# A change to a kernel

A Trainium2 kernel in raw Bass. Each change is traced through the code before it is run; then its result is given, and at the end why.

## The inputs

The reference program's inputs, by name, type and shape:

~~~text
L0_attn_x: float32 [4, 2048, 256]
L0_attn_Wqkv: float32 [768, 256]
L0_attn_bqkv: float32 [768]
L0_attn_Wpre: float32 [16, 16]
L0_attn_Wpost: float32 [16, 16]
L0_attn_Wout: float32 [256, 256]
L0_attn_bout: float32 [256]
L0_ffn_ln_gamma: float32 [256]
L0_ffn_ln_beta: float32 [256]
L0_ffn_mu: float32 [256, 16, 16]
L0_ffn_scale: float32 [1]
L0_ffn_w1: float32 [16, 256, 64]
L0_ffn_b1: float32 [16, 64]
L0_ffn_w2: float32 [16, 64, 256]
L0_ffn_b2: float32 [16, 256]
~~~

## The kernel

This version passes the check below. Parts that the changes do not touch are left out, as marked.

~~~python
from contextlib import ExitStack
import concourse.bass as bass
from concourse import mybir
import numpy as np
F32 = mybir.dt.float32
F32R = mybir.dt.float32r
F16 = mybir.dt.float16
I32 = mybir.dt.int32
ALU = mybir.AluOpType
ACT = mybir.ActivationFunctionType
X = mybir.AxisListType.X
P = 128
B, N, DIM = 4, 2048, 256
H, HD = 16, 16
HALF = HD // 2
KT = DIM // P
QI = P // H
TI = 16
NIT = N // (TI * QI)
TG = 8
GI = TG * QI
JT = N // P
NC = 4
CW = N // NC
JC = JT // NC
GQ = H // 4
E, S, HID = 16, 16, 64
ES = E * S
EP = E // 2
PSCALE = 4096.0
LN_EPS = 1e-5
NORM_EPS2 = 1e-24
MAGIC = 1597463007.0
LOW = -3.0e38
NEWTON = 3
PE_SLOT = dict(y=2, turn_u=11, logits=12, turn_c=15)
ACT_SLOT = dict(turn_u=11, weigh=13, turn_c=15)
DVE_MID = dict(residual=3, norm1=5, norm2=7, squares=8, unit=10, keep=13, combine=14)
DVE_END = dict(stats1=3, stats2=5, shift=7, colmax=13)
POOL_SLOT = dict(bias=2, root1=9, root2=11, root3=14)
def seq_layer(nc, x, xT, wqk, wv, bqk, bv, wpre, wpost, imask, wout, bout, gamma, beta, mu, scale,
              w1, b1, w2, b2, cos_t, sin_t, ident_d, out):
    ctx = ExitStack()
    with ctx:
        def sb(name, shape, dt=F32):
            return ctx.enter_context(nc.sbuf_tensor(name, shape, dt))
        def sem(name):
            return ctx.enter_context(nc.semaphore(name))
        d_x1 = nc.dram_tensor("d_x1", (B, NIT, P, DIM), F32).ap()
        d_xn = nc.dram_tensor("d_xn", (B, NIT, P, DIM), F32).ap()
        d_lg = nc.dram_tensor("d_lg", (B, NIT, P, ES), F32).ap()
        d_ct = nc.dram_tensor("d_ct", (B, NIT, P, KT, P), F32).ap()
        big = sb("big", [P, JT * H * GI])
        PT = big[:, :].rearrange("p (j g i) -> p j g i", j=JT, g=H)
        KH = sb("KH", [P, KT, N], F32R)
        KL = sb("KL", [P, KT, N], F32R)
        V = sb("V", [P, JT, DIM])
        Q = sb("Q", [P, KT, N])
        AH = sb("AH", [P, TG, KT, P], F32R)
        AL = sb("AL", [P, TG, KT, P], F32R)
        at = sb("at", [P, KT, P])
        pr = sb("pr", [P, 2, N])
        ph = sb("ph", [P, 2, N], F16)
        pl = sb("pl", [P, 2, N], F16)
        rh = sb("rh", [P, P], F16)
        rl = sb("rl", [P, P], F16)
# ... lines 67 to 77 left out
        scale_s = sb("scale_s", [P, 1])
        mu_s = sb("mu_s", [P, KT, ES])
        ident = sb("ident", [P, P])
        ones = sb("ones", [P, P])
# ... lines 82 to 87 left out
        ot = sb("ot", [P, GQ, P])
        xr = sb("xr", [P, DIM])
        xb = sb("xb", [P, DIM])
        t1 = sb("t1", [P, DIM])
# ... lines 92 to 94 left out
        xuT = sb("xuT", [P, KT, P])
        lg = sb("lg", [P, ES])
        ew = sb("ew", [P, ES])
        cT = sb("cT", [P, KT, P])
        colmax = sb("colmax", [P, ES])
        st = sb("st", [P, 6])
        mv = sb("mv", [P, 2])
        va = sb("va", [P, JT])
        ya = sb("ya", [P, JT])
        za = sb("za", [P, JT])
        ia = sb("ia", [P, JT], I32)
        nrm = sb("nrm", [P, 1])
        es_ = sb("es_", [P, 1])
        er = sb("er", [P, 1])
        mv2 = sb("mv2", [P, JT, 2])
        sts = sb("sts", [P, JT, 6])
        tt = sb("tt", [P, 1])
        o = 0
        def part(n):
            nonlocal o
            v = big[:, o:o + n]
            o += n
            return v
        cos_s, sin_s = part(N), part(N)
        wqk_s = part(KT * 4 * P).rearrange("p (k f) -> p k f", k=KT)
        wv_s = part(KT * DIM).rearrange("p (k f) -> p k f", k=KT)
        xT_s = [part(KT * CW).rearrange("p (k n) -> p k n", k=KT) for _ in range(2)]
        raw = [part(4 * CW).rearrange("p (o n) -> p o n", o=4) for _ in range(2)]
        ta, tb, tc, td, kr0, kr1 = [part(CW) for _ in range(6)]
        o = 0
        XN = part(JT * (DIM + 1)).rearrange("p (r d) -> p r d", r=JT)
        LG = part(JT * ES).rearrange("p (r e) -> p r e", r=JT)
        MB = part(ES)
        si = part(KT * DIM).rearrange("p (k d) -> p k d", k=KT)
        siT = part(KT * ES).rearrange("p (k e) -> p k e", k=KT)
        dg = part(KT * P).rearrange("p (k e) -> p k e", k=KT)
        SO = part(KT * DIM).rearrange("p (k d) -> p k d", k=KT)
        HB = part(EP * S).rearrange("p (a s) -> p a s", a=EP)
        HDg = part(EP * 2 * S).rearrange("p (a s) -> p a s", a=EP)
        Qf = Q[:, :, :].rearrange("p k n -> p (k n)")
        w1_s = Qf[:, 0:KT * E * HID].rearrange("p (k e h) -> p k e h", k=KT, e=E)
        w2_s = Qf[:, KT * E * HID:KT * E * HID + EP * DIM].rearrange("p (a d) -> p a d", a=EP)
        b2_s = pr[:, 0, 0:KT * DIM].rearrange("p (k d) -> p k d", k=KT)
        b1_s = pr[:, 0, KT * DIM:KT * DIM + EP]
        cm = pr[:, 0, KT * DIM + EP:KT * DIM + EP + KT]
        rslot = pr[:, 0, KT * DIM + EP + KT:KT * DIM + EP + 2 * KT]
        X1 = V
        psS = ctx.enter_context(nc.psum_tensor("psS", [P, NC, CW], F32))
        psP = ctx.enter_context(nc.psum_tensor("psP", [P, 2, CW], F32))
        psO = ctx.enter_context(nc.psum_tensor("psO", [P, CW], F32))
        psM = ctx.enter_context(nc.psum_tensor("psM", [P, CW], F32))
        s_const = sem("s_const")
        s_setup = sem("s_setup")
        s_carry = sem("s_carry")
        s_gone = sem("s_gone")
        s_w = sem("s_w")
        s_xT = [sem("s_xT0"), sem("s_xT1")]
        s_qk = sem("s_qk")
        s_raw = sem("s_raw")
        s_v = sem("s_v")
        s_vc = sem("s_vc")
        s_rk = sem("s_rk")
        s_kh = sem("s_kh")
        s_rq = sem("s_rq")
        s_A = sem("s_A")
        s_S = sem("s_S")
        s_mx = sem("s_mx")
# ... lines 162 to 167 left out
        s_evA = sem("s_evA")
        s_F = sem("s_F")
        s_oc = sem("s_oc")
        s_xr = sem("s_xr")
        s_xb = sem("s_xb")
        s_y = sem("s_y")
        s_dv = sem("s_dv")
        s_nw = sem("s_nw")
        s_t1 = sem("s_t1")
        s_seed = sem("s_seed")
        s_root = sem("s_root")
# ... lines 179 to 188 left out
        s_CT = sem("s_CT")
        s_CTc = sem("s_CTc")
        s_st = sem("s_st")
        s_ld = sem("s_ld")
        s_ldc = sem("s_ldc")
        s_mp = sem("s_mp")
        s_md = sem("s_md")
        s_ma = sem("s_ma")
        s_out = sem("s_out")
        FROM_ONE = [s_A, s_rs, s_pl, s_D, s_F, s_y, s_mx, s_exp, s_ph,
                    s_evD, s_evA, s_oc, s_CTc, s_t1, s_xb, s_st, s_nw]
        block = ctx.enter_context(nc.Block())
        CONSTS = [(wpre_s[:, :], wpre), (wpost_s[:, :], wpost), (imask_s[:, :], imask), (bqk_s[:, :], bqk),
                  (bv_s[:, :], bv), (wout_s[:, :, :], wout), (bout_s[:, :], bout),
                  (gamma_s[:, :], gamma), (beta_s[:, :], beta), (scale_s[:, :], scale),
                  (mu_s[:, :, :], mu), (ident[:, :], ident_d)]
        def apart(e):
            e.sem_inc(s_carry, 1)
        def barrier(e, k):
            e.drain().then_inc(s_gone, 1)
            e.wait_ge(s_gone, 5 * k)
            apart(e)
        MEET = 3
        MP_MAXT, MP_MB, MP_SLOTS = 1, 2, 3
        MP_SIT, MP_H, MP_SO = 4, 5, 6
        MP = 6 + JT
        MD_CM, MD_DG = 1, 2
        MD_MB = 3
        MD_SUB = 4
        MD_REC, MD_SI, MD_SIT, MD_HB, MD_HZ, MD_SO = 9, 10, 11, 12, 13, 14
        MD_ROW = MD_SO
        MD_OUT = MD_ROW + 2 * JT + 1 + 3 + 4 * NEWTON
        MD = MD_OUT + 4
        MA = 6
        @block.sync
        def _(sp):
            for dst, src in CONSTS:
                sp.dma_start(dst, src).then_inc(s_const, 16)
            barrier(sp, 1)
            with sp.Fori(0, B) as b:
                sp.dma_start(wqk_s, wqk).then_inc(s_w, 16)
                sp.dma_start(wv_s, wv).then_inc(s_w, 16)
                sp.dma_start(cos_s, cos_t).then_inc(s_w, 16)
                sp.dma_start(sin_s, sin_t).then_inc(s_w, 16)
                for c in range(NC):
                    if c >= 2:
                        sp.wait_ge(s_v, b * (NC * 2) + 2 * (c - 1))
                    sp.dma_start(xT_s[c % 2], xT[b][:, :, c * CW:(c + 1) * CW]).then_inc(s_xT[c % 2], 16)
                barrier(sp, b * MEET + 2)
                def row_stores(r):
                    R = b * NIT + r
                    sp.wait_ge(s_t1, R + 1)
                    sp.wait_ge(s_xb, R + 1)
                    sp.dma_start(xr[:, :], x[b][r]).then_inc(s_xr, 16)
                    sp.wait_ge(s_x1, R + 1)
                    sp.dma_start(d_x1[b][r], x1[:, :]).then_inc(s_st, 16)
                    sp.wait_ge(s_xn, R + 1)
                    sp.dma_start(d_xn[b][r], xn[:, :]).then_inc(s_st, 16)
                    sp.wait_ge(s_Lc, R + 1)
                    sp.dma_start(d_lg[b][r], lg[:, :]).then_inc(s_st, 16)
                    sp.wait_ge(s_CTc, R + 1 + 1)
                    sp.dma_start(d_ct[b][r], cT[:, :, :]).then_inc(s_st, 16)
                with sp.Fori(0, NIT) as r:
                    row_stores(r)
                sp.wait_ge(s_st, (b + 1) * (64 * NIT) + 1)
                apart(sp)
                barrier(sp, b * MEET + 3)
                sp.dma_start(LG, d_lg[b].rearrange("r p e -> p r e")).then_inc(s_ld, 16)
                sp.dma_start(XN[:, :, 0:DIM], d_xn[b].rearrange("r p d -> p r d")).then_inc(s_ld, 16)
                sp.dma_start(w1_s, w1).then_inc(s_ld, 16)
                sp.dma_start(w2_s, w2).then_inc(s_ld, 16)
                sp.dma_start(b1_s, b1).then_inc(s_ld, 16)
                sp.dma_start(b2_s, b2).then_inc(s_ld, 16)
                sp.dma_start(X1[:, :, :], d_x1[b].rearrange("r p d -> p r d")).then_inc(s_ld, 16)
                sp.wait_ge(s_mp, b * MP + MP_SLOTS)
                sp.dma_start(LG, d_ct[b].rearrange("r p k n -> p r (k n)")).then_inc(s_ldc, 16)
                for q in range(4):
                    sp.wait_ge(s_md, b * MD + MD_OUT + q + 1)
                    sp.dma_start(out[b][4 * q:4 * q + 4].rearrange("r p d -> p r d"),
                                 X1[:, 4 * q:4 * q + 4, :]).then_inc(s_out, 16)
                sp.wait_ge(s_out, (b + 1) * 64)
                apart(sp)
                barrier(sp, b * MEET + 4)
        @block.gpsimd
        def _(g):
            for s_ in FROM_ONE:
                g.sem_inc(s_, 1)
            g.memset(ones[:, :], 1.0).then_inc(s_setup, 1)
            barrier(g, 1)
            with g.Fori(0, B) as b:
                for c in range(NC):
                    n = slice(c * CW, (c + 1) * CW)
                    g.wait_ge(s_w, b * 64 + 64)
                    g.wait_ge(s_raw, b * (4 * NC) + 4 * c + 2)
                    q0, q1 = raw[c % 2][:, 0, :], raw[c % 2][:, 1, :]
                    base = b * (6 * NC) + 6 * c
                    if c >= 1:
                        g.wait_ge(s_rq, base)
                    g.tensor_tensor(tc, q0, cos_s[:, n], ALU.mult).then_inc(s_rq, 1)
                    g.tensor_tensor(td, q1, sin_s[:, n], ALU.mult).then_inc(s_rq, 1)
                    g.wait_ge(s_rq, base + 2)
                    g.tensor_tensor(Q[:, 0, n], tc, td, ALU.subtract).then_inc(s_rq, 1)
                    g.wait_ge(s_rq, base + 3)
                    g.tensor_tensor(tc, q0, sin_s[:, n], ALU.mult).then_inc(s_rq, 1)
                    g.tensor_tensor(td, q1, cos_s[:, n], ALU.mult).then_inc(s_rq, 1)
                    g.wait_ge(s_rq, base + 5)
                    g.tensor_tensor(Q[:, 1, n], tc, td, ALU.add).then_inc(s_rq, 1)
                barrier(g, b * MEET + 2)
                def premix(it, t, fresh):
                    T = (b * NIT + it) * TI + t
                    if not fresh:
                        g.wait_ge(s_S, T * NC - (TG - 1) * NC)
                    g.wait_ge(s_A, T * 3 + 1)
                    k = t % TG
                    i0 = it * (TI * QI) + t * QI
                    v = at[:, :, :].rearrange("p k (g i) -> p k g i", g=H)
                    g.tensor_tensor(v, Q[:, :, bass.ds(i0, QI)].unsqueeze(2).broadcast_to([P, KT, H, QI]),
                                    wpre_q[:, :].unsqueeze(1).unsqueeze(3).broadcast_to([P, KT, H, QI]),
                                    ALU.mult).then_inc(s_A, 1)
                    g.wait_ge(s_A, T * 3 + 1 + 1)
                    apart(g)
                    g.tensor_copy(AH[:, k, :, :], at[:, :, :]).then_inc(s_A, 1)
                    g.wait_ge(s_A, T * 3 + 2 + 1)
                    g.tensor_tensor(AL[:, k, :, :], at[:, :, :], AH[:, k, :, :].bitcast(F32),
                                    ALU.subtract).then_inc(s_A, 1)
                def add_bias(r):
                    R = b * NIT + r
                    g.wait_ge(s_xr, R * 16 + 16)
                    g.wait_ge(s_t1, R + 1)
                    g.tensor_tensor(xb[:, :], xr[:, :], bout_s[:, :], ALU.add).then_inc(s_xb, 1)
                def newton(r, k):
                    R = b * NIT + r
                    NW = 4 * NEWTON * 3
# ... lines 322 to 324 left out
                    for m in range(NEWTON):
# ... lines 326 to 328 left out
                        for op in ops:
                            g.wait_ge(s_nw, R * NW + n + 1)
                            apart(g)
                            op().then_inc(s_nw, 1)
                            n += 1
# ... lines 334 to 336 left out
                    g.wait_ge(s_nw, R * NW + n + 1)
                    apart(g)
                    if k < 2:
                        g.tensor_copy(z, y).then_inc(s_root, 1)
                    else:
                        g.tensor_tensor(z, y, scale_s[:, :], ALU.mult).then_inc(s_root, 1)
                WORK = {POOL_SLOT["bias"]: add_bias, POOL_SLOT["root1"]: lambda r: newton(r, 0),
                        POOL_SLOT["root2"]: lambda r: newton(r, 1),
                        POOL_SLOT["root3"]: lambda r: newton(r, 2)}
                for t in range(TI):
                    premix(0, t, t < TG)
                with g.Fori(1, NIT) as it:
                    for t in range(TI):
                        premix(it, t, False)
                        if t in WORK:
                            WORK[t](it - 1)
                for t in sorted(WORK):
                    WORK[t](NIT - 1)
                barrier(g, b * MEET + 3)
                barrier(g, b * MEET + 4)
        @block.scalar
        def _(a):
            barrier(a, 1)
            with a.Fori(0, B) as b:
                for c in range(NC):
                    for f in range(4):
                        a.wait_ge(s_qk, b * (4 * NC) + 4 * c + f + 1)
                        if c >= 2:
                            a.wait_ge(s_rq, b * (6 * NC) + 6 * (c - 1))
                            a.wait_ge(s_rk, b * (8 * NC) + 8 * (c - 1))
                        a.activation(raw[c % 2][:, f, :], psS[:, f, :], ACT.Identity,
                                     bias=bqk_s[:, f:f + 1]).then_inc(s_raw, 1)
                    for k, kr in enumerate((kr0, kr1)):
                        a.wait_ge(s_rk, b * (8 * NC) + 8 * c + 3 + 3 * k)
                        a.activation(KH[:, k, c * CW:(c + 1) * CW], kr, ACT.Copy).then_inc(s_kh, 1)
                barrier(a, b * MEET + 2)
                def exps(T, t, c, early):
                    cs = slice(c * CW, (c + 1) * CW)
                    if c == 0:
                        a.wait_ge(s_mx, T * 5 + 5 + 1)
                        a.wait_ge(s_rs, T * 3 + 1)
                        if not early:
                            a.wait_ge(s_pl, (T - 1) * 2 + 1)
                    a.activation(pr[:, t % 2, cs], psS[:, c, :], ACT.Exp, bias=nmax[:, 0:1], scale=1.0,
                                 accum_out=sums[:, c:c + 1]).then_inc(s_exp, 1)
                def evac(T, t, c, Gd):
                    a.wait_ge(s_D, T * NC + c + 1 + 1)
                    if t % TG == 0:
                        a.wait_ge(s_F, Gd + 1)
                    i0 = (t % TG) * QI
                    a.activation(PT[:, c * JC:(c + 1) * JC, :, i0:i0 + QI],
                                 psP[:, 1, :].rearrange("p (j g i) -> p j g i", j=JC, g=H),
                                 ACT.Copy).then_inc(s_evA, 1)
                def highs(T, t, early):
                    a.wait_ge(s_rs, T * 3 + 3 + 1)
                    if not early:
                        a.wait_ge(s_D, (T - 1) * NC + 1)
                    for h in range(2):
                        hs = slice(h * N // 2, (h + 1) * N // 2)
                        a.activation(ph[:, t % 2, hs], pr[:, t % 2, hs], ACT.Copy, scale=rs[:, 0:1]).then_inc(s_ph, 1)
                def out_copy(Gd, half, R):
                    a.wait_ge(s_F, Gd + 1 + 1)
                    a.wait_ge(s_y, R + 1)
                    a.activation(ot[:, :, half * GI:(half + 1) * GI],
                                 psO[:, 0:GQ * GI].rearrange("p (q i) -> p q i", q=GQ),
                                 ACT.Copy, scale=1.0 / PSCALE).then_inc(s_oc, 1)
                def turn(r):
                    R = b * NIT + r
                    a.wait_ge(s_xuT, R + 1)
                    a.activation(xuT[:, :, :], psM[:, 0:DIM].rearrange("p (k n) -> p k n", k=KT),
                                 ACT.Copy).then_inc(s_xuTc, 1)
                def weigh(r):
                    R = b * NIT + r
                    a.wait_ge(s_nrm, R + 1)
                    a.activation(ew[:, :], lg[:, :], ACT.Exp, bias=nrm[:, 0:1], scale=1.0,
                                 accum_out=es_[:, 0:1]).then_inc(s_E, 1)
                def store_c(r):
                    R = b * NIT + r
                    a.wait_ge(s_CT, R + 1)
                    a.activation(cT[:, :, :], psM[:, 0:ES].rearrange("p (k n) -> p k n", k=KT),
                                 ACT.Copy).then_inc(s_CTc, 1)
                WORK = {ACT_SLOT["turn_u"]: turn, ACT_SLOT["weigh"]: weigh, ACT_SLOT["turn_c"]: store_c}
                def slot(it, t, first):
                    T = (b * NIT + it) * TI + t
# ... lines 421 to 460 left out
        def _(v):
# ... lines 462 to 476 left out
            v.wait_ge(s_setup, 8)
            v.tensor_scalar(mv_, psM[:, 0:ES], NORM_EPS2, None, ALU.max).then_inc(s_setup, 1)
            n = 9
            def link(ins):
                nonlocal n
                ins.then_inc(s_setup, 1)
                n += 1
                v.wait_ge(s_setup, n)
# ... lines 485 to 494 left out
            with v.Fori(0, B) as b:
                v.memset(colmax[:, :], LOW).then_inc(s_dv, 1)
                for c in range(NC):
                    n_ = slice(c * CW, (c + 1) * CW)
                    v.wait_ge(s_w, b * 64 + 64)
                    for h in range(2):
                        v.wait_ge(s_v, b * (2 * NC) + 2 * c + h + 1)
# ... lines 502 to 508 left out
                    if c >= 1:
                        v.wait_ge(s_rk, base)
                    v.tensor_tensor(ta, k0, cos_s[:, n_], ALU.mult).then_inc(s_rk, 1)
                    v.tensor_tensor(tb, k1, sin_s[:, n_], ALU.mult).then_inc(s_rk, 1)
                    v.wait_ge(s_rk, base + 2)
                    v.tensor_tensor(kr0, ta, tb, ALU.subtract).then_inc(s_rk, 1)
                    v.wait_ge(s_rk, base + 3)
                    v.tensor_tensor(ta, k0, sin_s[:, n_], ALU.mult).then_inc(s_rk, 1)
                    v.tensor_tensor(tb, k1, cos_s[:, n_], ALU.mult).then_inc(s_rk, 1)
                    v.wait_ge(s_rk, base + 5)
                    v.tensor_tensor(kr1, ta, tb, ALU.add).then_inc(s_rk, 1)
# ... lines 520 to 525 left out
                def chunk_max(T, c):
                    v.wait_ge(s_S, T * NC + c + 1)
                    if c == 0:
                        v.wait_ge(s_mx, T * 5 + 1)
                    v.tensor_reduce(mx[:, c:c + 1], psS[:, c, :], X, ALU.max).then_inc(s_mx, 1)
                def tile_max(T):
                    v.wait_ge(s_mx, T * 5 + 4 + 1)
                    v.wait_ge(s_exp, T * NC + 1)
                    v.tensor_reduce(nmax[:, 0:1], mx[:, :], X, ALU.max, negate=True).then_inc(s_mx, 1)
                def evac(T, t, c, Gd):
                    v.wait_ge(s_D, T * NC + c + 1 + 1)
                    if t % TG == 0:
                        v.wait_ge(s_F, Gd + 1)
                    i0 = (t % TG) * QI
                    v.tensor_copy(PT[:, c * JC:(c + 1) * JC, :, i0:i0 + QI],
                                  psP[:, c % 2, :].rearrange("p (j g i) -> p j g i", j=JC, g=H))\
                        .then_inc(s_evD, 1)
                def recip(T):
                    v.wait_ge(s_exp, T * NC + NC + 1)
                    v.wait_ge(s_ph, T * 2 + 1)
                    v.wait_ge(s_pl, T * 2 + 1)
                    v.tensor_reduce(tot[:, 0:1], sums[:, :], X, ALU.add).then_inc(s_rs, 1)
                    v.wait_ge(s_rs, T * 3 + 1 + 1)
                    v.reciprocal(rec[:, 0:1], tot[:, 0:1]).then_inc(s_rs, 1)
                    v.wait_ge(s_rs, T * 3 + 2 + 1)
                    v.tensor_scalar(rs[:, 0:1], rec[:, 0:1], PSCALE, None, ALU.mult).then_inc(s_rs, 1)
                def low(T, t, h, early):
                    hs = slice(h * N // 2, (h + 1) * N // 2)
                    v.wait_ge(s_ph, T * 2 + h + 1 + 1)
                    if h == 0:
                        v.wait_ge(s_rs, T * 3 + 3 + 1)
                        if not early:
                            v.wait_ge(s_D, (T - 1) * NC + 1)
                    v.scalar_tensor_tensor(out=pl[:, t % 2, hs], in0=pr[:, t % 2, hs], scalar=rs[:, 0:1],
                                           in1=ph[:, t % 2, hs], op0=ALU.mult, op1=ALU.subtract)\
                        .then_inc(s_pl, 1)
                DV = 15
                cnt = [0]
                def chain(R, ins):
                    ins.then_inc(s_dv, 1)
                    cnt[0] += 1
                    v.wait_ge(s_dv, R * DV + cnt[0] + b + 1)
                    apart(v)
                def seed(R, src, low, op):
                    chain(R, v.tensor_scalar(va[:, 0:1], src, low, None, op))
                    chain(R, v.tensor_scalar(ia[:, 0:1], va[:, 0:1].bitcast(I32), 1, None,
                                             ALU.logical_shift_right))
                    v.tensor_scalar(ya[:, 0:1].bitcast(I32), ia[:, 0:1], -1.0, MAGIC,
                                    ALU.mult, ALU.add).then_inc(s_seed, 1)
                def residual(r):
                    R = b * NIT + r
                    cnt[0] = 0
                    v.wait_ge(s_y, R + 1 + 1)
                    v.wait_ge(s_xb, R + 1 + 1)
                    v.tensor_tensor(t1[:, :], psM[:, 0:DIM], xb[:, :], ALU.add).then_inc(s_t1, 1)
                    v.wait_ge(s_t1, R + 1 + 1)
                    chain(R, v.bn_stats(st[:, :], t1[:, :]))
                def stats(r):
                    R = b * NIT + r
                    chain(R, v.bn_aggr(mv[:, :], st[:, :]))
                    seed(R, mv[:, 1:2], LN_EPS, ALU.add)
                def norm1(r):
                    R = b * NIT + r
                    v.wait_ge(s_root, R * 3 + 1)
                    v.wait_ge(s_st, R * 64 + 1)
                    v.tensor_scalar(x1[:, :], t1[:, :], mv[:, 0:1], za[:, 0:1],
                                    ALU.subtract, ALU.mult).then_inc(s_x1, 1)
                    v.wait_ge(s_x1, R + 1)
                    chain(R, v.bn_stats(st[:, :], x1[:, :]))
                def norm2(r):
                    R = b * NIT + r
                    v.wait_ge(s_root, R * 3 + 2)
                    chain(R, v.tensor_scalar(t1[:, :], x1[:, :], mv[:, 0:1], za[:, 0:1],
                                             ALU.subtract, ALU.mult))
                    chain(R, v.tensor_tensor(t1[:, :], t1[:, :], gamma_s[:, :], ALU.mult))
                def shift(r):
                    R = b * NIT + r
                    v.tensor_tensor(xn[:, :], t1[:, :], beta_s[:, :], ALU.add).then_inc(s_xn, 1)
                def squares(r):
                    R = b * NIT + r
                    v.wait_ge(s_xn, R + 1)
                    chain(R, v.tensor_tensor_reduce(out=t1[:, :], in0=xn[:, :], in1=xn[:, :], scale=1.0,
                                                    scalar=0.0, op0=ALU.mult, op1=ALU.add,
                                                    accum_out=tt[:, 0:1]))
                    seed(R, tt[:, 0:1], NORM_EPS2, ALU.max)
                def unit(r):
                    R = b * NIT + r
                    v.wait_ge(s_root, R * 3 + 3)
                    v.tensor_scalar(xu[:, :], xn[:, :], za[:, 0:1], None, ALU.mult).then_inc(s_xu, 1)
                def keep(r):
                    R = b * NIT + r
                    v.wait_ge(s_L, R + 1)
                    v.tensor_copy(lg[:, :], psM[:, 0:ES]).then_inc(s_Lc, 1)
                    v.wait_ge(s_Lc, R + 1)
                    v.tensor_reduce(nrm[:, 0:1], lg[:, :], X, ALU.max, negate=True).then_inc(s_nrm, 1)
                def column(r):
                    R = b * NIT + r
                    chain(R, v.tensor_tensor(colmax[:, :], colmax[:, :], lg[:, :], ALU.max))
                def combine(r):
                    R = b * NIT + r
                    v.wait_ge(s_E, R + 1)
                    chain(R, v.reciprocal(er[:, 0:1], es_[:, 0:1]))
                    v.tensor_scalar(ew[:, :], ew[:, :], er[:, 0:1], None, ALU.mult).then_inc(s_C, 1)
                MID = {DVE_MID["residual"]: residual, DVE_MID["norm1"]: norm1, DVE_MID["norm2"]: norm2,
                       DVE_MID["squares"]: squares, DVE_MID["unit"]: unit, DVE_MID["keep"]: keep,
                       DVE_MID["combine"]: combine}
                END = {DVE_END["stats1"]: stats, DVE_END["stats2"]: stats, DVE_END["shift"]: shift,
                       DVE_END["colmax"]: column}
                def slot(it, t, first, work, last=False):
                    T = (b * NIT + it) * TI + t
# ... lines 636 to 658 left out
                for t in range(TI):
                    slot(0, t, True, None)
                with v.Fori(1, NIT - 1) as it:
                    for t in range(TI):
                        slot(it, t, False, it - 1)
                for t in range(TI):
                    slot(NIT - 1, t, False, NIT - 2, last=t == TI - 1)
                Tl = (b * NIT + NIT) * TI
                low(Tl - 1, TI - 1, 0, False)
                low(Tl - 1, TI - 1, 1, False)
                for t in (2, 1):
                    evac(Tl - t, TI - t, 0, 0)
                    evac(Tl - t, TI - t, 2, 0)
                for t in range(TI):
                    for steps in (MID, END):
                        if t in steps:
                            steps[t](NIT - 1)
                assert cnt[0] == DV, cnt
                barrier(v, b * MEET + 3)
                m0 = b * MD
                v.wait_ge(s_mp, b * MP + MP_MAXT)
                v.tensor_reduce(cm, psM[:, 0:ES].rearrange("p (k n) -> p k n", k=KT), X, ALU.max).then_inc(s_md, 1)
                v.wait_ge(s_md, m0 + MD_CM)
                v.tensor_tensor(dg, ident[:, :].unsqueeze(1).broadcast_to([P, KT, P]),
                                cm.unsqueeze(2).broadcast_to([P, KT, P]), ALU.mult).then_inc(s_md, 1)
                v.wait_ge(s_mp, b * MP + MP_MB)
                v.tensor_copy(MB, psM[:, 0:ES]).then_inc(s_md, 1)
                v.wait_ge(s_md, m0 + MD_MB)
                v.wait_ge(s_ld, b * 112 + 112)
                for q in range(4):
                    w = LG[:, 4 * q:4 * q + 4, :]
                    if q == 0:
                        v.memset(XN[:, :, DIM:DIM + 1], 1.0).then_inc(s_md, 1)
                    v.tensor_tensor(w, w, MB.unsqueeze(1).broadcast_to([P, 4, ES]), ALU.subtract).then_inc(s_md, 1)
                v.wait_ge(s_mp, b * MP + MP_SLOTS)
                v.reciprocal(rslot, psS[:, 0:2, DIM:DIM + 1].rearrange("p k a -> p (k a)")).then_inc(s_md, 1)
                v.wait_ge(s_md, m0 + MD_REC)
                v.tensor_tensor(si, psS[:, 0:2, 0:DIM], rslot.unsqueeze(2).broadcast_to([P, KT, DIM]),
                                ALU.mult).then_inc(s_md, 1)
                v.wait_ge(s_mp, b * MP + MP_SIT)
                v.tensor_copy(siT, psS[:, 2, :].rearrange("p (k e) -> p k e", k=KT)).then_inc(s_md, 1)
                v.wait_ge(s_mp, b * MP + MP_H)
                v.tensor_tensor(HB, psS[:, 3, 0:EP * S].rearrange("p (a s) -> p a s", a=EP),
                                b1_s.unsqueeze(2).broadcast_to([P, EP, S]), ALU.add).then_inc(s_md, 1)
                v.memset(HDg, 0.0).then_inc(s_md, 1)
                v.wait_ge(s_mp, b * MP + MP_SO)
                v.tensor_tensor(SO, psP[:, :, 0:DIM], b2_s, ALU.add).then_inc(s_md, 1)
                for r in range(JT):
                    v.wait_ge(s_mp, b * MP + MP_SO + r + 1)
                    v.tensor_tensor(X1[:, r, :], psS[:, r % 4, 0:DIM], X1[:, r, :], ALU.add).then_inc(s_md, 1)
                    v.wait_ge(s_md, m0 + MD_ROW + 2 * r + 1)
                    v.bn_stats(sts[:, r, :], X1[:, r, :]).then_inc(s_md, 1)
                n = MD_ROW + 2 * JT
                v.wait_ge(s_md, m0 + n)
                apart(v)
                for r in range(JT):
                    last = v.bn_aggr(mv2[:, r, :], sts[:, r, :])
                last.then_inc(s_md, 1)
                n += 1
                v.wait_ge(s_md, m0 + n)
                apart(v)
                def step(ins):
                    nonlocal n
                    ins.then_inc(s_md, 1)
                    n += 1
                    v.wait_ge(s_md, m0 + n)
                step(v.tensor_scalar(va[:, :], mv2[:, :, 1], LN_EPS, None, ALU.add))
                step(v.tensor_scalar(ia[:, :], va[:, :].bitcast(I32), 1, None, ALU.logical_shift_right))
                step(v.tensor_scalar(ya[:, :].bitcast(I32), ia[:, :], -1.0, MAGIC, ALU.mult, ALU.add))
# ... lines 728 to 732 left out
                assert n == MD_OUT, (n, MD_OUT)
                for r in range(JT):
                    done = v.tensor_scalar(X1[:, r, :], X1[:, r, :], mv2[:, r, 0:1], ya[:, r:r + 1],
                                           ALU.subtract, ALU.mult)
                    if r % 4 == 3:
                        done.then_inc(s_md, 1)
                barrier(v, b * MEET + 4)
        @block.tensor
        def _(pe):
            pe.wait_ge(s_setup, 7)
            for k in range(KT):
                mm = pe.matmul(psM[:, 0:ES], ones[:, :], big[:, k * ES:(k + 1) * ES], start=k == 0, stop=k == KT - 1)
            mm.then_inc(s_setup, 1)
            barrier(pe, 1)
            with pe.Fori(0, B) as b:
                pe.wait_ge(s_w, b * 64 + 64)
                for c in range(NC):
                    xc = xT_s[c % 2]
                    pe.wait_ge(s_xT[c % 2], b * (8 * NC) + 16 * (c // 2) + 16)
                    for f in range(4):
                        if c >= 1:
                            pe.wait_ge(s_raw, b * (4 * NC) + 4 * (c - 1) + f + 1)
                        for k in range(KT):
                            mm = pe.matmul(psS[:, f, :], wqk_s[:, k, f * P:(f + 1) * P], xc[:, k, :],
                                           start=k == 0, stop=k == KT - 1)
                        mm.then_inc(s_qk, 1)
                    for h in range(2):
                        if c >= 1:
                            pe.wait_ge(s_vc, b * (2 * NC) + 2 * (c - 1) + h + 1)
                        for j in range(2):
                            for k in range(KT):
                                j0 = (2 * h + j) * P
                                mm = pe.matmul(psP[:, h, j * DIM:(j + 1) * DIM], xc[:, k, j0:j0 + P],
                                               wv_s[:, k, :], start=k == 0, stop=k == KT - 1)
                        mm.then_inc(s_v, 1)
                barrier(pe, b * MEET + 2)
                def scores(T, t, c, fresh):
                    k8 = t % TG
                    if c == 0:
                        pe.wait_ge(s_A, T * 3 + 3 + 1)
                    if not fresh:
                        pe.wait_ge(s_exp, (T - 1) * NC + c + 1 + 1)
                    n = 0
                    for A_, K_ in ((AH, KH), (AL, KH), (AH, KL)):
                        for k in range(KT):
                            mm = pe.matmul(psS[:, c, :], A_[:, k8, k, :], K_[:, k, c * CW:(c + 1) * CW],
                                           start=n == 0, stop=n == 5)
                            n += 1
                    mm.then_inc(s_S, 1)
                def turn(T, t, c):
                    if c % 2 == 0:
                        pe.wait_ge(s_pl, T * 2 + c // 2 + 1 + 1)
                    pe.wait_ge((s_evD, s_evA)[c % 2], T * 2 + c // 2 + 1)
                    for j in range(JC):
                        cs = slice((c * JC + j) * P, (c * JC + j + 1) * P)
                        o_ = psP[:, c % 2, j * P:(j + 1) * P]
                        pe.matmul(o_, ph[:, t % 2, cs], rh[:, :], start=True, stop=False)
                        pe.matmul(o_, ph[:, t % 2, cs], rl[:, :], start=False, stop=False)
                        mm = pe.matmul(o_, pl[:, t % 2, cs], rh[:, :], start=False, stop=True)
                    mm.then_inc(s_D, 1)
                def output(Tn, Gd):
                    pe.wait_ge(s_oc, Gd + 1)
                    for c in range(NC):
                        pe.wait_ge((s_evD, s_evA)[c % 2], Tn * 2 - 1 + c // 2 + 1)
                        for j in range(c * JC, (c + 1) * JC):
                            for q in range(GQ):
                                for w in range(4):
                                    g_ = 4 * q + w
                                    mm = pe.matmul(psO[32 * w:32 * w + HD, q * GI:(q + 1) * GI],
                                                   V[:, j, g_ * HD:(g_ + 1) * HD], PT[:, j, g_, :],
                                                   start=j == 0 and q == 0, stop=j == JT - 1,
                                                   skip_group_check=True, tile_position=(0, 32 * w))
                    mm.then_inc(s_F, 1)
                def y(r):
                    R = b * NIT + r
                    pe.wait_ge(s_oc, R * 2 + 2 + 1)
                    pe.wait_ge(s_CTc, R + 1)
                    for q in range(GQ):
                        mm = pe.matmul(psM[:, 0:DIM], ot[:, q, :], wout_s[:, q, :], start=q == 0, stop=q == GQ - 1)
                    mm.then_inc(s_y, 1)
                def turn_u(r):
                    R = b * NIT + r
                    pe.wait_ge(s_xu, R + 1)
                    for k in range(KT):
                        mm = pe.transpose(psM[:, k * P:(k + 1) * P], xu[:, k * P:(k + 1) * P], ident[:, :])
                    mm.then_inc(s_xuT, 1)
                def logits(r):
                    R = b * NIT + r
                    pe.wait_ge(s_xuTc, R + 1)
                    for k in range(KT):
                        mm = pe.matmul(psM[:, 0:ES], xuT[:, k, :], mu_s[:, k, :], start=k == 0, stop=k == KT - 1)
                    mm.then_inc(s_L, 1)
                def turn_c(r):
                    R = b * NIT + r
                    pe.wait_ge(s_C, R + 1)
                    for k in range(KT):
                        mm = pe.transpose(psM[:, k * P:(k + 1) * P], ew[:, k * P:(k + 1) * P], ident[:, :])
                    mm.then_inc(s_CT, 1)
                WORK = {PE_SLOT["y"]: y, PE_SLOT["turn_u"]: turn_u, PE_SLOT["logits"]: logits,
                        PE_SLOT["turn_c"]: turn_c}
                def slot(it, t, first):
                    T = (b * NIT + it) * TI + t
                    G = (b * NIT + it) * 2
# ... lines 836 to 845 left out
                for t in range(TI):
                    slot(0, t, True)
                with pe.Fori(1, NIT) as it:
                    for t in range(TI):
                        slot(it, t, False)
# ... lines 851 to 857 left out
                for t in sorted(WORK):
                    WORK[t](NIT - 1)
                barrier(pe, b * MEET + 3)
                m0 = b * MP
                for k in range(KT):
                    mm = pe.transpose(psM[:, k * P:(k + 1) * P], colmax[:, k * P:(k + 1) * P], ident[:, :])
                mm.then_inc(s_mp, 1)
                pe.wait_ge(s_md, b * MD + MD_DG)
                for k in range(KT):
                    mm = pe.matmul(psM[:, k * P:(k + 1) * P], ones[:, :], dg[:, k, :], start=True, stop=True)
                mm.then_inc(s_mp, 1)
                for r in range(JT):
                    if r % 4 == 0:
                        pe.wait_ge(s_ma, b * MA + r // 4 + 1)
                    for k in range(KT):
                        mm = pe.matmul(psS[:, k, 0:DIM + 1], LG[:, r, k * P:(k + 1) * P], XN[:, r, :],
                                       start=r == 0, stop=r == JT - 1)
                mm.then_inc(s_mp, 1)
                pe.wait_ge(s_md, b * MD + MD_SI)
                for k in range(KT):
                    for h in range(KT):
                        o0 = h * ES + k * P
                        mm = pe.transpose(psS[:, 2, o0:o0 + P], si[:, k, h * P:(h + 1) * P], ident[:, :])
                mm.then_inc(s_mp, 1)
                pe.wait_ge(s_md, b * MD + MD_SIT)
                for e in range(E):
                    e2, a_ = e % 2, e // 2
                    for k in range(KT):
                        mm = pe.matmul(psS[e2 * HID:(e2 + 1) * HID, 3, a_ * S:(a_ + 1) * S],
                                       w1_s[:, k, e, :], siT[:, k, e * S:(e + 1) * S],
                                       start=k == 0, stop=k == KT - 1)
                mm.then_inc(s_mp, 1)
                pe.wait_ge(s_ma, b * MA + MA)
                for a_ in range(EP):
                    w = a_ % 4
                    mm = pe.matmul(psP[32 * w:32 * w + 32, a_ // 4, 0:DIM], HDg[:, a_, :], w2_s[:, a_, :],
                                   start=True, stop=True)
                mm.then_inc(s_mp, 1)
                pe.wait_ge(s_md, b * MD + MD_SO)
                pe.wait_ge(s_ldc, b * 16 + 16)
                for r in range(JT):
                    if r >= 4:
                        pe.wait_ge(s_md, b * MD + MD_ROW + 2 * (r - 4) + 1)
                    for k in range(KT):
                        mm = pe.matmul(psS[:, r % 4, 0:DIM], LG[:, r, k * P:(k + 1) * P], SO[:, k, :],
                                       start=k == 0, stop=k == KT - 1)
                    mm.then_inc(s_mp, 1)
                barrier(pe, b * MEET + 4)
def _tables():
    inv = (1.0 / np.float32(10000.0) ** (np.arange(0, HD, 2, dtype=np.float32) / np.float32(HD))).astype(np.float32)
    freqs = np.arange(N, dtype=np.float32)[:, None] * inv[None, :]
    both = []
    for f in (np.cos, np.sin):
        t = f(freqs.astype(np.float64)).astype(np.float32).T
        both.append(np.ascontiguousarray(np.tile(t, (H, 1))))
    return both
def kernel(**inputs):
    import concourse.bacc as bacc
    from concourse.bass_utils import run_bass_kernel_spmd as run
    a = {k[3:]: np.asarray(v) for k, v in inputs.items()}
    wq = a["attn_Wqkv"]
    order = (np.arange(H)[:, None] * HD + np.arange(HALF)[None, :]).reshape(-1)
    rows = np.concatenate([order, order + HALF, DIM + order, DIM + order + HALF])
    def halves(m):
        return m.reshape(KT, P, -1).transpose(1, 0, 2)
    def wide(v):
        return np.broadcast_to(v.reshape(1, -1), (P, v.size))
# ... lines 925 to 927 left out
    arrays = dict(
# ... lines 929 to 933 left out
        imask=np.tile(np.eye(QI, dtype=np.float32), (H, 1)),
        wout=wo, bout=wide(a["attn_bout"]), gamma=wide(a["ffn_ln_gamma"]), beta=wide(a["ffn_ln_beta"]),
        mu=halves(a["ffn_mu"].reshape(DIM, ES)), scale=wide(a["ffn_scale"]),
        w1=a["ffn_w1"].transpose(1, 0, 2).reshape(KT, P, E, HID).transpose(1, 0, 2, 3),
        b1=a["ffn_b1"].reshape(EP, P).T, w2=a["ffn_w2"].reshape(EP, P, DIM).transpose(1, 0, 2),
        b2=halves(np.repeat(a["ffn_b2"], S, axis=0)),
        cos_t=cos_t, sin_t=sin_t, ident_d=np.eye(P, dtype=np.float32),
# ... lines 941 to 943 left out
    args = {k: nc.dram_tensor("in_" + k, v.shape, F32, kind="ExternalInput").ap() for k, v in arrays.items()}
    out = nc.dram_tensor("out_0", (B, NIT, P, DIM), F32, kind="ExternalOutput").ap()
# ... lines 946 to 949 left out
~~~

## The check

Each version is built for the chip and then run in the instruction-level simulator with its race detector on. The run must end, and the outputs must be finite and agree with the reference within bounds. A version can fail by a data race, a semaphore race, a deadlock, NaN or inf, wrong values, a read of memory that it has not written, or a refusal by the build. The simulator fills memory that was never written with NaN and refuses most reads of bytes that still belong to an earlier tile.

## Change 1, to the kernel above

~~~diff
--- before.py
+++ after.py
@@ -115,15 +115,18 @@
             v = big[:, o:o + n]
             o += n
             return v
-        cos_s, sin_s = part(N), part(N)
-        wqk_s = part(KT * 4 * P).rearrange("p (k f) -> p k f", k=KT)
-        wv_s = part(KT * DIM).rearrange("p (k f) -> p k f", k=KT)
-        xT_s = [part(KT * CW).rearrange("p (k n) -> p k n", k=KT) for _ in range(2)]
+        cos_s, sin_s = pr[:, 0, :], pr[:, 1, :]
+        phf = ph[:, :, :].rearrange("p a n -> p (a n)").bitcast(F32)
+        plf = pl[:, :, :].rearrange("p a n -> p (a n)").bitcast(F32)
+        wqk_s = plf[:, 0:KT * 4 * P].rearrange("p (k f) -> p k f", k=KT)
+        wv_s = plf[:, KT * 4 * P:KT * (4 * P + DIM)].rearrange("p (k f) -> p k f", k=KT)
+        xT_s = [phf[:, i * KT * CW:(i + 1) * KT * CW].rearrange("p (k n) -> p k n", k=KT) for i in range(2)]
         raw = [part(4 * CW).rearrange("p (o n) -> p o n", o=4) for _ in range(2)]
         ta, tb, tc, td, kr0, kr1 = [part(CW) for _ in range(6)]
         o = 0
         XN = part(JT * (DIM + 1)).rearrange("p (r d) -> p r d", r=JT)
         LG = part(JT * ES).rearrange("p (r e) -> p r e", r=JT)
+        CT = part(JT * ES).rearrange("p (r e) -> p r e", r=JT)
         MB = part(ES)
         si = part(KT * DIM).rearrange("p (k d) -> p k d", k=KT)
         siT = part(KT * ES).rearrange("p (k e) -> p k e", k=KT)
@@ -134,10 +137,8 @@
         Qf = Q[:, :, :].rearrange("p k n -> p (k n)")
         w1_s = Qf[:, 0:KT * E * HID].rearrange("p (k e h) -> p k e h", k=KT, e=E)
         w2_s = Qf[:, KT * E * HID:KT * E * HID + EP * DIM].rearrange("p (a d) -> p a d", a=EP)
-        b2_s = pr[:, 0, 0:KT * DIM].rearrange("p (k d) -> p k d", k=KT)
-        b1_s = pr[:, 0, KT * DIM:KT * DIM + EP]
-        cm = pr[:, 0, KT * DIM + EP:KT * DIM + EP + KT]
-        rslot = pr[:, 0, KT * DIM + EP + KT:KT * DIM + EP + 2 * KT]
+        b2_s = part(KT * DIM).rearrange("p (k d) -> p k d", k=KT)
+        b1_s, cm, rslot = part(EP), part(KT), part(KT)
         X1 = V
         psS = ctx.enter_context(nc.psum_tensor("psS", [P, NC, CW], F32))
         psP = ctx.enter_context(nc.psum_tensor("psP", [P, 2, CW], F32))
@@ -224,44 +225,58 @@
         def _(sp):
             for dst, src in CONSTS:
                 sp.dma_start(dst, src).then_inc(s_const, 16)
-            barrier(sp, 1)
-            with sp.Fori(0, B) as b:
+            def tables():
                 sp.dma_start(wqk_s, wqk).then_inc(s_w, 16)
                 sp.dma_start(wv_s, wv).then_inc(s_w, 16)
                 sp.dma_start(cos_s, cos_t).then_inc(s_w, 16)
                 sp.dma_start(sin_s, sin_t).then_inc(s_w, 16)
+            tables()
+            barrier(sp, 1)
+            with sp.Fori(0, B) as b:
                 for c in range(NC):
                     if c >= 2:
                         sp.wait_ge(s_v, b * (NC * 2) + 2 * (c - 1))
                     sp.dma_start(xT_s[c % 2], xT[b][:, :, c * CW:(c + 1) * CW]).then_inc(s_xT[c % 2], 16)
                 barrier(sp, b * MEET + 2)
-                def row_stores(r):
-                    R = b * NIT + r
-                    sp.wait_ge(s_t1, R + 1)
+                def row_load(r):
+                    R = b * NIT + r
                     sp.wait_ge(s_xb, R + 1)
                     sp.dma_start(xr[:, :], x[b][r]).then_inc(s_xr, 16)
+                def row_stores(r):
+                    R = b * NIT + r
                     sp.wait_ge(s_x1, R + 1)
                     sp.dma_start(d_x1[b][r], x1[:, :]).then_inc(s_st, 16)
                     sp.wait_ge(s_xn, R + 1)
                     sp.dma_start(d_xn[b][r], xn[:, :]).then_inc(s_st, 16)
                     sp.wait_ge(s_Lc, R + 1)
                     sp.dma_start(d_lg[b][r], lg[:, :]).then_inc(s_st, 16)
-                    sp.wait_ge(s_CTc, R + 1 + 1)
+                    sp.wait_ge(s_CTc, R + 1)
                     sp.dma_start(d_ct[b][r], cT[:, :, :]).then_inc(s_st, 16)
-                with sp.Fori(0, NIT) as r:
+                def moe_rows(r0, r1):
+                    sp.dma_start(LG[:, r0:r1, :], d_lg[b][r0:r1].rearrange("r p e -> p r e")).then_inc(s_ld, 16)
+                    sp.dma_start(XN[:, r0:r1, 0:DIM], d_xn[b][r0:r1].rearrange("r p d -> p r d")).then_inc(s_ld, 16)
+                    sp.dma_start(CT[:, r0:r1, :], d_ct[b][r0:r1].rearrange("r p k n -> p r (k n)"))\
+                      .then_inc(s_ldc, 16)
+                    sp.dma_start(X1[:, r0:r1, :], d_x1[b][r0:r1].rearrange("r p d -> p r d")).then_inc(s_ldc, 16)
+                with sp.Fori(0, NIT - 1) as r:
+                    row_load(r)
                     row_stores(r)
-                sp.wait_ge(s_st, (b + 1) * (64 * NIT) + 1)
-                apart(sp)
-                barrier(sp, b * MEET + 3)
-                sp.dma_start(LG, d_lg[b].rearrange("r p e -> p r e")).then_inc(s_ld, 16)
-                sp.dma_start(XN[:, :, 0:DIM], d_xn[b].rearrange("r p d -> p r d")).then_inc(s_ld, 16)
+                row_load(NIT - 1)
+                tiles = (b + 1) * (NIT * TI)
+                sp.wait_ge(s_F, (b + 1) * (2 * NIT) + 1)
+                sp.wait_ge(s_A, tiles * 3 + 1)
+                sp.wait_ge(s_st, (b + 1) * (64 * NIT) - 64 + 1)
+                moe_rows(0, NIT - 1)
                 sp.dma_start(w1_s, w1).then_inc(s_ld, 16)
                 sp.dma_start(w2_s, w2).then_inc(s_ld, 16)
                 sp.dma_start(b1_s, b1).then_inc(s_ld, 16)
                 sp.dma_start(b2_s, b2).then_inc(s_ld, 16)
-                sp.dma_start(X1[:, :, :], d_x1[b].rearrange("r p d -> p r d")).then_inc(s_ld, 16)
-                sp.wait_ge(s_mp, b * MP + MP_SLOTS)
-                sp.dma_start(LG, d_ct[b].rearrange("r p k n -> p r (k n)")).then_inc(s_ldc, 16)
+                row_stores(NIT - 1)
+                sp.wait_ge(s_st, (b + 1) * (64 * NIT) + 1)
+                apart(sp)
+                moe_rows(NIT - 1, NIT)
+                tables()
+                barrier(sp, b * MEET + 3)
                 for q in range(4):
                     sp.wait_ge(s_md, b * MD + MD_OUT + q + 1)
                     sp.dma_start(out[b][4 * q:4 * q + 4].rearrange("r p d -> p r d"),
@@ -269,6 +284,7 @@
                 sp.wait_ge(s_out, (b + 1) * 64)
                 apart(sp)
                 barrier(sp, b * MEET + 4)
+            sp.wait_ge(s_w, (B + 1) * 64)
         @block.gpsimd
         def _(g):
             for s_ in FROM_ONE:
@@ -684,7 +700,7 @@
                 v.wait_ge(s_mp, b * MP + MP_MB)
                 v.tensor_copy(MB, psM[:, 0:ES]).then_inc(s_md, 1)
                 v.wait_ge(s_md, m0 + MD_MB)
-                v.wait_ge(s_ld, b * 112 + 112)
+                v.wait_ge(s_ld, b * 128 + 128)
                 for q in range(4):
                     w = LG[:, 4 * q:4 * q + 4, :]
                     if q == 0:
@@ -703,6 +719,7 @@
                 v.memset(HDg, 0.0).then_inc(s_md, 1)
                 v.wait_ge(s_mp, b * MP + MP_SO)
                 v.tensor_tensor(SO, psP[:, :, 0:DIM], b2_s, ALU.add).then_inc(s_md, 1)
+                v.wait_ge(s_ldc, b * 64 + 64)
                 for r in range(JT):
                     v.wait_ge(s_mp, b * MP + MP_SO + r + 1)
                     v.tensor_tensor(X1[:, r, :], psS[:, r % 4, 0:DIM], X1[:, r, :], ALU.add).then_inc(s_md, 1)
@@ -894,12 +911,12 @@
                                    start=True, stop=True)
                 mm.then_inc(s_mp, 1)
                 pe.wait_ge(s_md, b * MD + MD_SO)
-                pe.wait_ge(s_ldc, b * 16 + 16)
+                pe.wait_ge(s_ldc, b * 64 + 64)
                 for r in range(JT):
                     if r >= 4:
                         pe.wait_ge(s_md, b * MD + MD_ROW + 2 * (r - 4) + 1)
                     for k in range(KT):
-                        mm = pe.matmul(psS[:, r % 4, 0:DIM], LG[:, r, k * P:(k + 1) * P], SO[:, k, :],
+                        mm = pe.matmul(psS[:, r % 4, 0:DIM], CT[:, r, k * P:(k + 1) * P], SO[:, k, :],
                                        start=k == 0, stop=k == KT - 1)
                     mm.then_inc(s_mp, 1)
                 barrier(pe, b * MEET + 4)
~~~

### Trace

1. Hunks in order.
 - Views: `cos_s`/`sin_s` move from `big` to `pr`, `wqk_s`/`wv_s` to `pl` viewed as F32, `xT_s` to `ph` viewed as F32. `CT` is a new part of `big`.
 - `b2_s`, `b1_s`, `cm`, `rslot` move from `pr` to `big`.
 - Sync queue: `tables()` is issued before barrier 1 and again before each barrier `b * MEET + 3`. `row_load` is split from `row_stores`, and the `s_t1` wait goes. The `s_CTc` wait drops from `R + 1 + 1` to `R + 1`. MoE loads are issued early in two parts. New waits on `s_F`, `s_A`, `s_st`; a final wait on `s_w`.
 - Vector: the `s_ld` constant becomes 128, with a new `s_ldc` wait of 64.
 - PE: the `s_ldc` constant becomes 64, and the operand `LG` becomes `CT`.

2. Sizes of the views. `ph` and `pl` hold 2 × 2048 F16 = 4096 elements, which is 2048 F32. `xT_s` takes 2 × KT × CW = 2 × 2 × 512 = 2048, exactly full. `wqk_s` takes 2 × 4 × 128 = 1024 and `wv_s` 512, so 1536 of 2048. `cos_s` and `sin_s` each fill one 2048-element half of `pr`. All stay in bounds.

3. `big` holds 16 × 16 × 64 = 16384 F32. The MoE carve runs XN 4112, LG 8208, CT 12304, MB 12560, si 13072, siT 13584, dg 13840, SO 14352, HB 14480, HDg 14736, b2 15248, then 8 + 2 + 2 gives 15260. It fits. The setup phase carve is smaller than before.

4. Do the early MoE loads and `tables()` overwrite live attention data? Sync waits `s_F` at `(b + 1) * (2 * NIT) + 1`. `s_F` is in `FROM_ONE`, so it starts at 1 and rises twice per iteration: for b = 0 the target is 33, which means all 32 `output` groups are complete. `output` waits `s_evD`/`s_evA`, the evacuations wait `s_D`, and `turn` reads `ph` and `pl` after `s_pl`. `low` is the last reader of `pr`. So `PT`, `V`, `ph`, `pl` and `pr` are finished with. `Q` is covered by `sp.wait_ge(s_A, tiles * 3 + 1)`, three increments per tile plus the initial 1. That closes the overwrite.

5. DRAM readback: `s_st` starts at 1. Fifteen rows of four stores give 960, and the wait for b = 0 is 1024 − 64 + 1 = 961, with no further store issued. All increments must therefore have arrived, which suits the Trainium skill's rule in DMA: Bandwidth & Descriptors that only the full count shows the data has landed. The last row waits 1025 before `moe_rows(NIT - 1, NIT)`. Sound.

6. Counts. `s_ld`: two loads in each `moe_rows` call, twice, is 64; plus four weight loads, 64; total 128, as waited. `s_ldc`: `CT` and `X1`, twice, is 64, as waited on PE and Vector. `s_w`: four loads per `tables()`, B + 1 calls, and the final wait `(B + 1) * 64` matches. A use in trip b waits `b * 64 + 64`, and later tables are issued only after those users have finished, through `s_F` and `s_A`.

7. Can `tables()` during b spoil the MoE phase? The MoE constants no longer live in `pr`, and `w1_s`/`w2_s` live in `Q`, which GpSimd rewrites only after barrier 4. At b = 0 `tables()` runs beside setup; the printed setup matmul reads `big` and `ones`, not `pr` or `pl`. Part of that setup is left out and is not guessed at.

8. `row_load` without the `s_t1` wait: `xr` is read only by `add_bias`, which increments `s_xb`. `s_xb` starts at 1, so `R + 1` means rows 0..R−1 have been added. `xb` itself is guarded by `g.wait_ge(s_t1, R + 1)` in `add_bias`. The removed wait was redundant. `row_load(NIT - 1)` precedes the `s_F` wait, so row 15 can proceed and no cycle forms.

9. The `s_CTc` wait: `sp.wait_ge(s_CTc, R + 1)` and then the store of `cT` into `d_ct[b][r]`. Does it still await the write of row R? `s_CTc` remains in `FROM_ONE`, so GpSimd's `g.sem_inc(s_, 1)` sets it to 1 before barrier 1. `store_c(R)` adds 1 on completion.
 - R = 0: before `store_c(0)` the value is 1; the wait asks for 1 and passes at once.
 - R = 7: after `store_c(6)` the value is 8; the wait asks for 8.
 - R = 15: after `store_c(14)` it is 16; the wait asks for 16.
 In every trip after R = 0 the wait is met by the previous row's increment. PE's `y` uses the same value, `pe.wait_ge(s_CTc, R + 1)`, precisely to mean "the previous row has been evacuated".

10. Does another wait of Sync order it? The preceding one is `sp.wait_ge(s_Lc, R + 1)`, raised by `keep` in slot 13. After `keep` come `nrm`, the Exp in `weigh`, `combine` at slot 14, `turn_c` at slot 15, and only then `store_c`. Nothing there precedes `s_Lc`. In the other direction `store_c` waits only `s_CT`, raised by PE after `s_C`; none of that chain waits for this DMA's `s_st`. The next `s_st` wait, in `norm1(R + 1)`, comes after. So the DMA read of `cT` and the ScalarE write of `cT` for the same row are unordered.

11. What is read? At R = 0 the DMA, issued soon after `s_Lc`, very likely reads `cT` before its first write. For later rows it takes row R−1's transposed weights, or a mix. The read of unwritten bytes comes first in time on the likely schedule, but its remedy here is the missing order; a DMA copy of the fill does no arithmetic on it. `store_c(0)` then writes the same bytes with nothing ordering it after the DMA, well before MoE consumes `d_ct`.

12. Remaining places: `CT` is a legal SBUF F32 stationary operand, written by DMA and awaited at `s_ldc` 64. The `X1` read by Vector has its own `s_ldc` wait. The XN ones column, written by `memset`, is disjoint from the DMA's columns 0..255.

13. Weighing: views, space, counts and early loads hold. The lowered `s_CTc` threshold leaves the `d_ct` store and `store_c` unordered in every row, on every schedule. The forecast is a data race on `cT` in row 0 of batch 0. A report of the never-written read of `cT` is the main alternative, with NaN behind it.

Verdict before the run: it fails with a data race (chance of passing: 3 in 100).

### Result

The version read memory that it had not written, or went out of bounds.

~~~text
RuntimeError: Attempt to read data for sbuf tensor cT (id: 50) accessed memory that's uninitialized
~~~

## Trying a fix

Steps 9 to 11 found this. The message names `cT`, the source of the `d_ct[b][r]` store. `sp.wait_ge(s_CTc, R + 1)` is met by the initial 1. It must require `R + 1 + 1`, which only `store_c(R)` supplies; PE's `y` rightly keeps `R + 1`.

~~~diff
--- before.py
+++ after.py
@@ -251,5 +251,5 @@
                     sp.wait_ge(s_Lc, R + 1)
                     sp.dma_start(d_lg[b][r], lg[:, :]).then_inc(s_st, 16)
-                    sp.wait_ge(s_CTc, R + 1)
+                    sp.wait_ge(s_CTc, R + 1 + 1)
                     sp.dma_start(d_ct[b][r], cT[:, :, :]).then_inc(s_st, 16)
                 def moe_rows(r0, r1):
~~~

The store of row R now follows `store_c(R)`, and `store_c(R + 1)` still follows the store through the `s_st` wait in `norm1(R + 1)`. The chain to `store_c` never waits for this store, so no cycle forms. The early MoE loads and `tables()` keep their `s_F`, `s_A` and `s_st` waits, and the totals of 128 and 64 hold. The remaining risk is the left-out setup beside the first `tables()`, or a race that the early stop hid. Chance of passing: 88 in 100.

The patched version passed the check.

The run confirms that the restored threshold passes the check; the patched version was not run on a chip. It cures the fault and gives up only the lowered `s_CTc` wait, keeping the moved views, early MoE loads and second `tables()`. The first try says `sp.wait_ge(s_CTc, R + 1)` "is met by the initial 1". That holds only for row 0 of batch 0; in later rows the previous row's `store_c` meets it. The printed lines show no other place to mend.

## Why change 1 failed

The rule comes from the code: with a count starting at 1, row R's own increment is reached only at `R + 1 + 1`. Before the change that threshold protected the store. Afterwards the reverse order, `store_c(R + 1)` behind the store of row R, still held through the `s_st` wait in `norm1(R + 1)`, but nothing held the store behind its own row's write.

The message names no instruction, but the `d_ct[b][r]` store is the only printed reader of `cT`. From the second row on, its wait needs `store_c(0)`, which writes all of `cT`. So in the printed code the reported read can only be the store of row 0, b = 0.

A chip could be harmed too, by the code's ordering: the store may take the previous row's `cT` or a mixture into `d_ct`, whence `CT` feeds the output matmul.

The trace in hindsight. Step 9 reached the real cause, and step 11 described the reported read. Step 13 went wrong in ranking: it forecast "a data race on `cT` in row 0" first and kept the never-written read as the alternative. Step 11 itself held that the read "comes first in time on the likely schedule", then set it aside because a copied fill does no arithmetic. That is beside the point, since the check lists a read of memory the version has not written as a failure in its own right. The store is released by slot 13's `keep`, ahead of `turn_c` in slot 15, so the read is likely to meet unwritten bytes before any conflicting write exists to pair it with.

Deciding steps that hold on recount are 3, with 15260 elements of `big`, and 6, with 128 for `s_ld` and 64 for `s_ldc`. The missing order of step 10 is real, and the patched version supplies it.

To carry over. When a wait's threshold is changed, recount it from the semaphore's starting value, here 1 from `FROM_ONE`, for the first trip. If that trip's wait is met before the buffer's only writer can run, and no other wait holds the read behind that writer, then for a DMA's read of an SBUF source, as here, expect the uninitialized read to be reported ahead of the race behind it wherever the read is likely to run first.
